# A change to a kernel

A Trainium2 kernel in Tile for eight cores. Each change is traced through the code before it is run; then its result is given, and at the end why.

## The inputs

From the reference program:

~~~python
kernel_name = 'mk_adaln_d1_jaxref_r8_b30915'
~~~

The reference program's inputs, by name, type and shape, before any split over the cores:

~~~text
L0_attn_x: bfloat16 [4, 256, 256]
L0_attn_Wq: bfloat16 [256, 2048]
L0_attn_Wk: bfloat16 [256, 512]
L0_attn_Wv: bfloat16 [256, 512]
L0_attn_Wo: bfloat16 [2048, 256]
L0_ffn_gate_w: bfloat16 [16, 256]
L0_ffn_sgate_w: bfloat16 [1, 256]
L0_ffn_w13: bfloat16 [16, 352, 256]
L0_ffn_w2: bfloat16 [16, 256, 176]
L0_ffn_shared_gate_up_w: bfloat16 [1408, 256]
L0_ffn_shared_down_w: bfloat16 [256, 704]
L0_c: bfloat16 [4, 256]
L0_wmod: bfloat16 [256, 1536]
~~~

## The kernel

This version passes the check below. Lines that stand in the diff are not repeated here, as marked.

~~~python
import ml_dtypes
import numpy as np
from concourse import mybir, bass
from concourse.libnrt import PhysicalAddress, get_dma_mask_from_physical, logical_to_physical_core_id
BF = mybir.dt.bfloat16
F = mybir.dt.float32
ALU = mybir.AluOpType
ACT = mybir.ActivationFunctionType
AX = mybir.AxisListType
PSUM = bass.MemoryType.PSUM
POOL = mybir.EngineType.Pool
def input_shard_spec():
    b = ("core_a", "core_b")
    return {
        "L0_attn_x": (b, None, None),
        "L0_c": (b, None),
        "L0_attn_Wq": (None, "hbm"),
        "L0_attn_Wk": (None, "hbm"),
        "L0_attn_Wv": (None, "hbm"),
        "L0_attn_Wo": ("hbm", None),
        "L0_ffn_w13": ("hbm", None, None),
        "L0_ffn_w2": ("hbm", None, None),
        "L0_ffn_shared_down_w": (None, "hbm"),
    }
def _peer(arm, rank):
# ... lines 26 to 42 stand in the diff
            sel[par, par * 8 + p // 16, p] = 1.0
# ... lines 44 to 217 stand in the diff
                    if j < 11:
                        T.transpose(p[:, jj, hh * 128:(hh + 1) * 128], w2c[:, hh, j::11], ident)
# ... lines 220 to 385 stand in the diff
~~~

## The check

Each version is built for the chip and then run in the instruction-level simulator with its race detector on. The run must end, and the outputs must be finite and agree with the reference within bounds. A version can fail by a data race, a semaphore race, a deadlock, NaN or inf, wrong values, a read of memory that it has not written, or a refusal by the build. The simulator fills memory that was never written with NaN and refuses most reads of bytes that still belong to an earlier tile. Tile gives a tile its slot at its first write; tiles of one tag take their slots in the order in which the code first writes them, while other ready work may be reordered; a deadlock over slots is found when the kernel is built. The race detector takes semaphore waits and drains, with what follows from them, as order. Queue order serves between TensorE's matmuls and transposes, except in the row-tile case below; on another engine it does not order a compute instruction's write after an earlier compute instruction's read, whatever the distance. It also counts as data races, when nothing orders them, two engines on one PSUM bank and 32-partition quadrant, reads included; two matmuls from different row tiles of one tiling mode into one bank and quadrant; and two Pool instructions in which different Q7 cores both read or both write the same 16 partitions, the cores being counted from each operand's start partition. A wait on an engine's compute instruction covers its earlier compute instructions. Most reads of SBUF or PSUM bytes last written under another tensor's name are refused, padding included.

## Change 1, to the kernel above

~~~diff
--- before.py
+++ after.py
@@ -26,17 +26,20 @@
     lg = arm.logical - arm.logical % 8 + rank
     ph = logical_to_physical_core_id(lg, arm.node_id_4 & 1, trn_type="TRN2")
     return PhysicalAddress.from_phys(ph), get_dma_mask_from_physical(arm.pa.phys, ph)
+PE, DVE, SPE, ACTE = mybir.EngineType.PE, mybir.EngineType.DVE, mybir.EngineType.SP, mybir.EngineType.Activation
+def _peer_mask(arm, r):
+    base = arm.logical - arm.logical % 8
+    src = logical_to_physical_core_id(base + r, arm.node_id_4 & 1, trn_type="TRN2")
+    dst = logical_to_physical_core_id(base, arm.node_id_4 & 1, trn_type="TRN2")
+    return get_dma_mask_from_physical(src, dst)
 def _consts():
     d, s = 128, 256
     inv = 1.0 / (10000.0 ** (np.arange(0, d, 2, dtype=np.float32) / d))
     fr = np.arange(s, dtype=np.float32)[:, None] * inv[None, :]
     emb = np.concatenate([fr, fr], axis=1).T
-    cos, sin = np.cos(emb), np.sin(emb)
     ident = np.eye(128)
     mask = np.where(np.arange(128)[None, :] > np.arange(128)[:, None], -1e30, 0.0)
-    sgn = np.where(np.arange(128) < 64, -1.0, 1.0)[:, None]
-    sc = d ** -0.5
-    tab = np.concatenate([ident, mask, cos, sin, cos * sc, sin * sgn * sc, sin * sc, -cos * sgn * sc], axis=1)
+    tab = np.concatenate([ident, mask, np.cos(emb), np.sin(emb)], axis=1)
     sel = np.zeros((2, 17, 256), np.float32)
     for par in range(2):
         for p in range(128):
@@ -44,174 +47,257 @@
         sel[par, 16, 128:] = 1.0
     return tab.astype(ml_dtypes.bfloat16), sel.astype(ml_dtypes.bfloat16)
 def kernel(tc, ins, outs):
+    with tc.manual_schedule(engines={PE, DVE, SPE, ACTE, POOL}):
+        _body(tc, ins, outs)
+def _body(tc, ins, outs):
     nc = tc.nc
     V, S, G, T, SP = nc.vector, nc.scalar, nc.gpsimd, nc.tensor, nc.sync
     tab_np, sel_np = _consts()
     tab_d = nc.inline_tensor(tab_np, name="ctab")
     sel_d = nc.inline_tensor(sel_np, name="csel")
-    par = SP.partition_id() % 2
     out = outs[0]
+    SC = 128 ** -0.5
     with tc.tile_pool(name="w", bufs=1) as wp, \
          tc.tile_pool(name="k", bufs=2) as kp, \
          tc.tile_pool(name="ps", bufs=1, space=PSUM) as pp:
-        def ps(shape, dt=F, tag="a", bufs=4):
-            return pp.tile(shape, dt, name="ps_" + tag, tag=tag, bufs=bufs)
-        x_sb = wp.tile([128, 2, 256], BF, name="x_sb")
+        BUFS = {"a": 3, "t": 2, "o": 1, "m": 1, "acc": 1}
+        def ps(shape, dt=F, tag="a"):
+            return pp.tile(shape, dt, name="ps_" + tag, tag=tag, bufs=BUFS[tag])
+        def sb(shape, dt, name):
+            return wp.tile(shape, dt, name=name)
+        x_sb = sb([128, 2, 256], BF, "x_sb")
         SP.dma_start(out=x_sb[:], in_=ins["L0_attn_x"][0].rearrange("(n p) d -> p n d", p=128))
-        tab = wp.tile([128, 1792], BF, name="tab")
-        S.dma_start(out=tab[:, 0:256], in_=tab_d[:, 0:256])
-        c_sb = wp.tile([128, 2], BF, name="c_sb")
+        c_sb = sb([128, 2], BF, "c_sb")
         with nc.allow_non_contiguous_dma(reason="256 values, hidden on partitions"):
             S.dma_start(out=c_sb[:], in_=ins["L0_c"][0].rearrange("(k p) -> p k", p=128))
         wm_d = ins["L0_wmod"][:, :].rearrange("(k p) n -> p k n", p=128)
-        wm = wp.tile([128, 2, 1536], BF, name="wm")
+        wm = sb([128, 2, 1536], BF, "wm")
         SP.dma_start(out=wm[:, :, 0:512], in_=wm_d[:, :, 0:512])
-        def wload(name, cols):
-            t = wp.tile([128, 2, cols], BF, name=name)
-            return t
-        wk, wv, wq = wload("wk", 256), wload("wv", 256), wload("wq", 1024)
+        im = sb([128, 256], BF, "im")
+        S.dma_start(out=im[:], in_=tab_d[:, 0:256])
+        wk, wv, wq = sb([128, 2, 256], BF, "wk"), sb([128, 2, 256], BF, "wv"), sb([128, 2, 1024], BF, "wq")
         SP.dma_start(out=wk[:], in_=ins["L0_attn_Wk"][:, :].rearrange("(k p) n -> p k n", p=128))
-        S.dma_start(out=tab[:, 256:1792], in_=tab_d[:, 256:1792])
+        tk = sb([128, 2, 2, 256], BF, "tk")
+        S.dma_start(out=tk[:, 0], in_=tab_d[:, 256:768].rearrange("p (c t) -> p c t", c=2))
         wq_d = ins["L0_attn_Wq"][:, :].rearrange("(k p) n -> p k n", p=128)
         SP.dma_start(out=wq[:, :, 0:512], in_=wq_d[:, :, 0:512])
         SP.dma_start(out=wv[:], in_=ins["L0_attn_Wv"][:, :].rearrange("(k p) n -> p k n", p=128))
         SP.dma_start(out=wq[:, :, 512:1024], in_=wq_d[:, :, 512:1024])
-        wo = wp.tile([128, 8, 256], BF, name="wo")
+        SP.dma_start(out=wm[:, :, 512:1536], in_=wm_d[:, :, 512:1536])
+        wo = sb([128, 8, 256], BF, "wo")
         SP.dma_start(out=wo[:], in_=ins["L0_attn_Wo"][:, :].rearrange("(h p) n -> p h n", p=128))
-        SP.dma_start(out=wm[:, :, 512:1536], in_=wm_d[:, :, 512:1536])
-        gate_sb = wp.tile([17, 256], BF, name="gate_sb")
+        par = SP.partition_id() % 2
+        w13T = sb([128, 2, 2816], BF, "w13T")
+        SP.dma_start_transpose(out=w13T[:], in_=ins["L0_ffn_w13"][:, :, :].flatten_outer_dims())
+        sguT = sb([128, 2, 2, 352], BF, "sguT")
+        sgu_d = ins["L0_ffn_shared_gate_up_w"]
+        for gu in range(2):
+            SP.dma_start_transpose(out=sguT[:, :, gu, :], in_=sgu_d[bass.ds(par * 352 + gu * 704, 352), :])
+        gate_sb = sb([17, 256], BF, "gate_sb")
         SP.dma_start(out=gate_sb[0:16, :], in_=ins["L0_ffn_gate_w"][:, :])
         SP.dma_start(out=gate_sb[16:17, :], in_=ins["L0_ffn_sgate_w"][:, :])
-        sel = wp.tile([17, 256], BF, name="sel")
+        w2n = sb([128, 8, 2, 176], BF, "w2n")
+        SP.dma_start(out=w2n[:], in_=ins["L0_ffn_w2"][:, :, :].rearrange("e (p n) i -> p e n i", n=2))
+        sdn = sb([128, 2, 352], BF, "sdn")
+        SP.dma_start(out=sdn[:], in_=ins["L0_ffn_shared_down_w"][:, :].rearrange("(p n) i -> p n i", n=2))
+        sel = sb([17, 256], BF, "sel")
         SP.dma_start(out=sel[:], in_=sel_d[bass.ds(par, 1), :, :].rearrange("o e p -> (o e) p"))
-        w2n = wp.tile([128, 8, 2, 176], BF, name="w2n")
-        SP.dma_start(out=w2n[:], in_=ins["L0_ffn_w2"][:, :, :].rearrange("e (p n) i -> p e n i", n=2))
-        w2c = wp.tile([128, 2, 1408], BF, name="w2c")
-        for n in range(2):
-            G.tensor_copy(w2c[:, n, :].rearrange("p (e i) -> p e i", e=8), w2n[:, :, n, :])
-        sdn = wp.tile([128, 2, 352], BF, name="sdn")
-        SP.dma_start(out=sdn[:], in_=ins["L0_ffn_shared_down_w"][:, :].rearrange("(p n) i -> p n i", n=2))
-        w13T = wp.tile([128, 2, 2816], BF, name="w13T")
-        w13P = wp.tile([128, 2, 2, 1408], BF, name="w13P")
-        sguT = wp.tile([128, 2, 2, 352], BF, name="sguT")
-        sgu_d = ins["L0_ffn_shared_gate_up_w"]
-        SP.dma_start_transpose(out=w13T[:], in_=ins["L0_ffn_w13"][:, :, :].flatten_outer_dims())
-        for gu in range(2):
-            SP.dma_start_transpose(out=sguT[:, :, gu, :], in_=sgu_d[bass.ds(par * 352 + gu * 704, 352), :])
-        for k in range(2):
-            G.tensor_copy(w13P[:, k].rearrange("p g (e i) -> p g e i", e=8),
-                          w13T[:, k, :].rearrange("p (e g i) -> p g e i", e=8, g=2))
-        ident = tab[:, 0:128]
-        mask = tab[:, 128:256]
-        cs_q = tab[:, 256:768].rearrange("p (c t) -> p c t", c=2)
-        cs_k1 = tab[:, 768:1280].rearrange("p (c t) -> p c t", c=2)
-        cs_k2 = tab[:, 1280:1792].rearrange("p (c t) -> p c t", c=2)
-        recv1 = [wp.tile([128, 256], BF, name=f"recv1_{t}") for t in range(2)]
-        recv2 = [wp.tile([128, 8, 256], BF, name=f"recv2_{t}") for t in range(2)]
+        ident = im[:, 0:128]
+        mask = im[:, 128:256]
+        warm = sb([128, 512], BF, "warm")
+        V.memset(warm[:], 0.0)
+        pw_ = ps([128, 512], F, "acc")
+        for _ in range(9):
+            T.matmul(pw_[:], lhsT=warm[:, 0:128], rhs=warm[:], start=True, stop=True)
+        mhalf = sb([128, 2], F, "mhalf")
+        G.memset(mhalf[:], -0.5)
+        ebase = sb([128, 16], F, "ebase")
+        G.memset(ebase[:], float(np.e))
+        sgn = sb([128, 2], F, "sgn")
+        G.memset(sgn[0:64, 0:1], -1.0)
+        G.memset(sgn[64:128, 0:1], 1.0)
+        G.memset(sgn[0:64, 1:2], 1.0)
+        G.memset(sgn[64:128, 1:2], -1.0)
+        recv1 = [sb([128, 256], BF, f"recv1_{t}") for t in range(2)]
+        recv2 = [sb([128, 8, 256], BF, f"recv2_{t}") for t in range(2)]
         for t in range(2):
-            G.memset(recv2[t][:], 0.0)
-        identf = wp.tile([128, 128], F, name="identf")
-        V.tensor_copy(identf[:], ident)
-        mhalf = wp.tile([128, 1], F, name="mhalf")
-        G.memset(mhalf[:], -0.5)
-        def layernorm(src, dst_ap, name):
-            st = kp.tile([128, 6], F, name=name + "st")
-            V.bn_stats(st[:], src)
-            mv = kp.tile([128, 2], F, name=name + "mv")
-            V.bn_aggr(mv[:], st[:])
-            rs = kp.tile([128, 1], F, name=name + "rs")
-            ve = kp.tile([128, 1], F, name=name + "ve")
-            G.tensor_scalar(ve[:], mv[:, 1:2], 1e-5, None, ALU.add)
-            G.tensor_tensor(rs[:], ve[:], mhalf[:], ALU.pow)
-            V.tensor_scalar(dst_ap, src, mv[:, 0:1], rs[:], ALU.subtract, ALU.mult)
-        def modulate_T(xh, hT, t, s1, s0):
-            p = ps([128, 2, 128], F, "t", 2)
+            V.memset(recv2[t][:], 0.0)
+        def lnorm(srcs, outs_, name):
+            n = len(srcs)
+            mv = kp.tile([128, n, 2], F, name=name + "mv")
+            for i, s_ in enumerate(srcs):
+                st = kp.tile([128, 6], F, name=name + f"st{i}")
+                V.bn_stats(st[:], s_)
+                V.bn_aggr(mv[:, i, :], st[:])
+            ve = kp.tile([128, n], F, name=name + "ve")
+            V.tensor_scalar(ve[:], mv[:, :, 1], 1e-5, None, ALU.add)
+            rs = kp.tile([128, n], F, name=name + "rs")
+            G.tensor_tensor(rs[:], ve[:], mhalf[:, 0:n], ALU.pow)
+            for i, s_ in enumerate(srcs):
+                V.tensor_scalar(outs_[i], s_, mv[:, i, 0:1], rs[:, i:i + 1], ALU.subtract, ALU.mult)
+        def modulate_T(xh, hT, t, s1, s0, tag):
+            p = ps([128, 2, 128], F, tag)
             for k in range(2):
                 T.transpose(p[:, k, :], xh[:, k * 128:(k + 1) * 128], identf[:])
-            for k in range(2):
-                V.tensor_scalar(hT[:, k, t * 128:(t + 1) * 128], p[:, k, :], s1[:, k:k + 1], s0[:, k:k + 1], ALU.mult, ALU.add)
-        th = wp.tile([128, 2], F, name="th")
+            V.tensor_scalar(hT[:, 0, t * 128:(t + 1) * 128], p[:, 0, :], s1[:, 0:1], s0[:, 0:1], ALU.mult, ALU.add)
+            S.activation(hT[:, 1, t * 128:(t + 1) * 128], p[:, 1, :], ACT.Identity, bias=s0[:, 1:2], scale=s1[:, 1:2])
+        th = sb([128, 2], F, "th")
         S.activation(th[:], c_sb[:], ACT.Tanh, scale=0.5)
-        sc2 = wp.tile([128, 2], F, name="sc2")
-        V.scalar_tensor_tensor(sc2[:], th[:], 1.0, c_sb[:], ALU.add, ALU.mult)
-        V.tensor_scalar(sc2[:], sc2[:], 0.5, None, ALU.mult)
-        scb = wp.tile([128, 2, 2], BF, name="scb")
+        ch = sb([128, 2], F, "ch")
+        G.tensor_scalar(ch[:], c_sb[:], 0.5, None, ALU.mult)
+        identf = sb([128, 128], F, "identf")
+        xh = [sb([128, 256], F, f"xh{t}") for t in range(2)]
+        sc2 = sb([128, 2], F, "sc2")
+        scb = sb([128, 2, 2], BF, "scb")
+        mv = sb([128, 2, 2], F, "l1mv")
+        for i in range(2):
+            st = kp.tile([128, 6], F, name="l1st")
+            V.bn_stats(st[:], x_sb[:, i, :])
+            V.bn_aggr(mv[:, i, :], st[:])
+        ve = sb([128, 2], F, "l1ve")
+        V.tensor_scalar(ve[:], mv[:, :, 1], 1e-5, None, ALU.add)
+        rs = sb([128, 2], F, "l1rs")
+        G.tensor_tensor(rs[:], ve[:], mhalf[:], ALU.pow)
+        V.tensor_copy(identf[:], ident)
+        V.scalar_tensor_tensor(sc2[:], th[:], 1.0, ch[:], ALU.add, ALU.mult)
         V.tensor_copy(scb[:, 0, :], sc2[:])
         V.tensor_tensor(scb[:, 1, :], sc2[:], scb[:, 0, :], ALU.subtract)
-        scr = wp.tile([128, 2, 2, 128], BF, name="scr")
-        V.tensor_copy(scr[:], scb[:].unsqueeze(3).to_broadcast([128, 2, 2, 128]))
+        for i in range(2):
+            V.tensor_scalar(xh[i][:], x_sb[:, i, :], mv[:, i, 0:1], rs[:, i:i + 1], ALU.subtract, ALU.mult)
         kz = [(k, z) for k in range(2) for z in range(2)]
-        def modcols(base, name):
-            p = ps([128, 4], F, "a")
+        def modcols(base, name, tag):
+            p = ps([128, 4], F, tag)
             for j in range(4):
                 for k, z in kz:
                     T.matmul(p[:, j:j + 1], lhsT=wm[:, k, base + j * 128: base + (j + 1) * 128], rhs=scb[:, z, k:k + 1], start=(k + z == 0), stop=(k + z == 2))
-            m = wp.tile([128, 4], F, name=name)
+            m = sb([128, 4], F, name)
             V.tensor_copy(m[:, 0:2], p[:, 0:2])
             V.tensor_scalar(m[:, 2:4], p[:, 2:4], 1.0, None, ALU.add)
             return m
-        xh = [kp.tile([128, 256], F, name=f"xh{t}") for t in range(2)]
+        G.tensor_scalar(tk[:, 1, 0, :], tk[:, 0, 1, :], sgn[:, 0:1], None, ALU.mult)
+        G.tensor_scalar(tk[:, 1, 1, :], tk[:, 0, 0, :], sgn[:, 1:2], None, ALU.mult)
+        scr = sb([128, 2, 2, 128], BF, "scr")
+        m1 = modcols(0, "mod1", "m")
+        hT = sb([128, 2, 256], BF, "hT")
         for t in range(2):
-            layernorm(x_sb[:, t, :], xh[t][:], f"l1{t}")
-        m1 = modcols(0, "mod1")
-        hT = wp.tile([128, 2, 256], BF, name="hT")
-        for t in range(2):
-            modulate_T(xh[t], hT, t, m1[:, 2:4], m1[:, 0:2])
-        k1 = [wp.tile([128, 256], BF, name=f"k1_{j}") for j in range(2)]
-        k2 = [wp.tile([128, 256], BF, name=f"k2_{j}") for j in range(2)]
-        for j in range(2):
-            p = ps([128, 2, 256])
+            modulate_T(xh[t], hT, t, m1[:, 2:4], m1[:, 0:2], "t")
+        kk = [sb([128, 2, 256], BF, f"kk{h}") for h in range(2)]
+        v_sb = sb([128, 2, 256], BF, "v_sb")
+        ab = {}
+        oT = sb([128, 2, 8, 128], BF, "oT")
+        tab_k = tk[:].rearrange("p u c t -> p c u t")
+        def Kp(h, t):
+            ts = slice(t * 128, (t + 1) * 128)
+            p = ps([128, 2, 128], F, "a")
             for k in range(2):
-                T.matmul(p[:, 0, :], lhsT=wk[:, k, j * 128:(j + 1) * 128], rhs=hT[:, k, :], start=(k == 0), stop=(k == 1))
+                T.matmul(p[:, 0, :], lhsT=wk[:, k, h * 128:(h + 1) * 128], rhs=hT[:, k, ts], start=(k == 0), stop=(k == 1))
             for k in range(2):
                 for half in range(2):
-                    T.matmul(p[half * 64:(half + 1) * 64, 1, :], lhsT=wk[:, k, j * 128 + (1 - half) * 64: j * 128 + (2 - half) * 64], rhs=hT[:, k, :], start=(k == 0), stop=(k == 1), tile_position=(0, half * 64))
-            for dst, cs in ((k1[j], cs_k1), (k2[j], cs_k2)):
-                tmp = kp.tile([128, 2, 256], F, name="ktmp")
-                V.tensor_tensor(tmp[:], p[:], cs, ALU.mult)
-                V.tensor_tensor(dst[:], tmp[:, 0, :], tmp[:, 1, :], ALU.add)
-        v_sb = wp.tile([128, 2, 256], BF, name="v_sb")
-        p = ps([128, 2, 256])
-        for t in range(2):
+                    T.matmul(p[half * 64:(half + 1) * 64, 1, :], lhsT=wk[:, k, h * 128 + (1 - half) * 64: h * 128 + (2 - half) * 64], rhs=hT[:, k, ts], start=(k == 0), stop=(k == 1), tile_position=(0, half * 64))
+            tmp = kp.tile([128, 2, 2, 128], F, name="ktmp")
+            V.scalar_tensor_tensor(tmp[:], p[:].unsqueeze(1).to_broadcast([128, 2, 2, 128]), SC, tab_k[:, :, :, ts], ALU.mult, ALU.mult)
+            G.tensor_tensor(kk[h][:, :, ts], tmp[:, :, 0, :], tmp[:, :, 1, :], ALU.add)
+        qps = {}
+        def Qpe(t, g):
+            p = ps([128, 4, 128], F, "a")
+            for i in range(4):
+                h = g * 4 + i
+                for k in range(2):
+                    T.matmul(p[:, i, :], lhsT=wq[:, k, h * 128:(h + 1) * 128], rhs=hT[:, k, t * 128:(t + 1) * 128], start=(k == 0), stop=(k == 1))
+            qps[t, g] = p
+        def Qab(t, g):
+            a = sb([128, 4, 2, 128], BF, f"ab{t}{g}")
+            V.tensor_tensor(a[:], qps[t, g][:].unsqueeze(2).to_broadcast([128, 4, 2, 128]),
+                            tk[:, 0, :, t * 128:(t + 1) * 128].unsqueeze(1).to_broadcast([128, 4, 2, 128]), ALU.mult)
+            ab[t, g] = a
+        def Vp():
+            p = ps([128, 2, 256], F, "o")
+            for t in range(2):
+                for k in range(2):
+                    T.matmul(p[:, t, :], lhsT=hT[:, k, t * 128:(t + 1) * 128], rhs=wv[:, k, :], start=(k == 0), stop=(k == 1))
+            S.copy(v_sb[:], p[:])
+        st_ = {}
+        def Sc(t, g, h0=0):
+            w = 128 * (t + 1)
+            n = 4 // (t + 1)
+            if h0 == 0:
+                st_[t, g] = (sb([128, 4, w], BF, f"pr{t}{g}"), sb([128, 4], F, f"nm{t}{g}"), sb([128, 4], F, f"ss{t}{g}"))
+            pr, nm, ss = st_[t, g]
+            sp_ = ps([128, n, w], F, "a")
+            for i in range(n):
+                for ci in range(2):
+                    T.matmul(sp_[:, i, :], lhsT=ab[t, g][:, h0 + i, ci, :], rhs=kk[g][:, ci, 0:w], start=(ci == 0), stop=False)
+                T.matmul(sp_[:, i, t * 128:w], lhsT=ident, rhs=mask, start=False, stop=True)
+            V.tensor_reduce(nm[:, h0:h0 + n], sp_[:], AX.X, ALU.max, negate=True)
+            for i in range(n):
+                h = h0 + i
+                S.activation(pr[:, h, :], sp_[:, i, :], ACT.Exp, bias=nm[:, h:h + 1], scale=1.0, accum_out=ss[:, h:h + 1])
+        dg = {}
+        def Dg(t, g):
+            pr, nm, ss = st_[t, g]
+            rc = sb([128, 4], BF, f"rc{t}{g}")
+            with nc.allow_low_precision(reason="probabilities are bf16"):
+                V.reciprocal(rc[:], ss[:])
+            d = sb([128, 4, 128], BF, f"dg{t}{g}")
+            G.tensor_tensor(d[:], ident.unsqueeze(1).to_broadcast([128, 4, 128]), rc[:].unsqueeze(2).to_broadcast([128, 4, 128]), ALU.mult)
+            dg[t, g] = d
+        pts = {}
+        def PT(t, g, kb, eng=None):
+            pr = st_[t, g][0]
+            p = ps([128, 4, 128], F, "t")
+            for h in range(4):
+                T.matmul(p[:, h, :], lhsT=pr[:, h, kb * 128:(kb + 1) * 128], rhs=dg[t, g][:, h, :], start=True, stop=True)
+            o = sb([128, 4, 128], BF, f"pts{t}{g}{kb}")
+            if eng is V:
+                V.tensor_copy(o[:], p[:])
+            else:
+                S.copy(o[:], p[:])
+            pts[t, g, kb] = o
+        def O(t, g, eng=None):
+            p = ps([128, 4, 128], F, "o")
+            for kb in range(t + 1):
+                T.matmul(p[:], lhsT=v_sb[:, kb, g * 128:(g + 1) * 128], rhs=pts[t, g, kb][:], start=(kb == 0), stop=(kb == t))
+            d = oT[:, t, g * 4:(g + 1) * 4, :]
+            if eng is V:
+                V.tensor_copy(d, p[:])
+            else:
+                S.copy(d, p[:])
+        gB = sb([128, 2, 256], F, "gB")
+        def gates():
+            G.tensor_copy(scr[:], scb[:].unsqueeze(3).to_broadcast([128, 2, 2, 128]))
+            p = ps([128, 2, 256], F, "m")
+            for gi, base in enumerate((512, 1280)):
+                for k, z in kz:
+                    T.matmul(p[:, gi, :], lhsT=scr[:, z, k, :], rhs=wm[:, k, base:base + 256], start=(k + z == 0), stop=(k + z == 2))
+            gx = sb([128, 2, 256], F, "gx")
+            S.activation(gx[:], p[:], ACT.Copy, scale=2.0)
+            return gx
+        def gates2(gx):
+            cl, sg_ = sb([128, 2, 256], F, "gcl"), sb([128, 2, 256], F, "gsg")
+            for gi in range(2):
+                G.tensor_scalar(cl[:, gi], gx[:, gi], -0.5, 0.5, ALU.max, ALU.min)
+                G.tensor_scalar(sg_[:, gi], gx[:, gi], 0.0, 0.5, ALU.is_ge, ALU.subtract)
+                G.tensor_tensor(cl[:, gi], gx[:, gi], cl[:, gi], ALU.subtract)
+                G.tensor_tensor(gB[:, gi], cl[:, gi], sg_[:, gi], ALU.add)
+        gateT = sb([128, 2, 17], BF, "gateT")
+        def gate_T():
+            p = ps([128, 2, 32], BF, "m")
             for k in range(2):
-                T.matmul(p[:, t, :], lhsT=hT[:, k, t * 128:(t + 1) * 128], rhs=wv[:, k, :], start=(k == 0), stop=(k == 1))
-        S.copy(v_sb[:], p[:])
-        ab = [wp.tile([128, 4, 2, 256], BF, name=f"ab{g}") for g in range(2)]
-        for g in range(2):
-            for hp in range(2):
-                p = ps([128, 2, 256])
-                for i in range(2):
-                    h = g * 4 + hp * 2 + i
-                    for k in range(2):
-                        T.matmul(p[:, i, :], lhsT=wq[:, k, h * 128:(h + 1) * 128], rhs=hT[:, k, :], start=(k == 0), stop=(k == 1))
-                V.tensor_tensor(ab[g][:, hp * 2:hp * 2 + 2],
-                                p[:].unsqueeze(2).to_broadcast([128, 2, 2, 256]),
-                                cs_q.unsqueeze(1).to_broadcast([128, 2, 2, 256]), ALU.mult)
-        m2 = modcols(768, "mod2")
-        gB = []
-        for gi, base in enumerate((512, 1280)):
-            p = ps([128, 256])
-            for k, z in kz:
-                T.matmul(p[:], lhsT=scr[:, z, k, :], rhs=wm[:, k, base:base + 256], start=(k + z == 0), stop=(k + z == 2))
-            gx = kp.tile([128, 256], F, name="gx")
-            S.copy(gx[:], p[:])
-            sg_ = kp.tile([128, 256], F, name="gsgn")
-            G.tensor_scalar(sg_[:], gx[:], 0.0, 2.0, ALU.is_ge, ALU.mult)
-            G.tensor_scalar(sg_[:], sg_[:], -1.0, None, ALU.add)
-            G.tensor_tensor(gx[:], gx[:], sg_[:], ALU.mult)
-            G.tensor_scalar(gx[:], gx[:], 0.25, None, ALU.max)
-            g_ = wp.tile([128, 256], F, name=f"gB{gi}")
-            G.tensor_tensor(g_[:], gx[:], sg_[:], ALU.mult)
-            gB.append(g_)
-        p = ps([128, 2, 32], BF, "t", 2)
-        for k in range(2):
-            T.transpose(p[:, k, 0:17], gate_sb[:, k * 128:(k + 1) * 128], ident[0:17, 0:17])
-        gateT = wp.tile([128, 2, 17], BF, name="gateT")
-        V.tensor_copy(gateT[:], p[:, :, 0:17])
-        w2T = wp.tile([128, 14, 256], BF, name="w2T")
-        for j0 in range(0, 14, 4):
+                T.transpose(p[:, k, 0:17], gate_sb[:, k * 128:(k + 1) * 128], ident[0:17, 0:17])
+            V.tensor_copy(gateT[:], p[:, :, 0:17])
+        w13P = sb([128, 2, 2, 1408], BF, "w13P")
+        def compact13(k, gu, eng):
+            o = w13P[:, k, gu, :].rearrange("p (e i) -> p e i", e=8)
+            i = w13T[:, k, :].rearrange("p (e g i) -> p e g i", e=8, g=2)[:, :, gu, :]
+            (eng.copy if eng is S else eng.tensor_copy)(o, i)
+        w2c = sb([128, 2, 1408], BF, "w2c")
+        def compact2(n, eng):
+            o = w2c[:, n, :].rearrange("p (e i) -> p e i", e=8)
+            (eng.copy if eng is S else eng.tensor_copy)(o, w2n[:, :, n, :])
+        w2T = sb([128, 14, 256], BF, "w2T")
+        def w2tr(j0, eng, tag="t"):
             n = min(4, 14 - j0)
-            p = ps([128, 4, 256], BF, "t", 2)
+            p = ps([128, 4, 256], BF, tag)
             for jj in range(n):
                 j = j0 + jj
                 for hh in range(2):
@@ -220,166 +306,218 @@
                     else:
                         c0, c1 = (j - 11) * 128, min(352, (j - 10) * 128)
                         T.transpose(p[0:c1 - c0, jj, hh * 128:(hh + 1) * 128], sdn[:, hh, c0:c1], ident)
+            cp = eng.copy if eng is S else eng.tensor_copy
             if j0 + n < 14:
-                V.tensor_copy(w2T[:, j0:j0 + n, :], p[:, 0:n, :])
+                cp(w2T[:, j0:j0 + n, :], p[:, 0:n, :])
             else:
-                V.tensor_copy(w2T[:, j0:j0 + 1, :], p[:, 0:1, :])
-                V.tensor_copy(w2T[0:96, j0 + 1:j0 + 2, :], p[0:96, 1:2, :])
-        oT = wp.tile([128, 8, 2, 128], BF, name="oT")
-        x1 = [wp.tile([128, 256], F, name=f"x1_{t}") for t in range(2)]
-        h2T = wp.tile([128, 2, 256], BF, name="h2T")
+                cp(w2T[:, j0:j0 + 1, :], p[:, 0:1, :])
+                cp(w2T[0:96, j0 + 1:j0 + 2, :], p[0:96, 1:2, :])
+        part = [sb([128, 256], BF, f"part{t}") for t in range(2)]
+        xp = [sb([128, 256], F, f"xp{t}") for t in range(2)]
+        x1 = [sb([128, 256], F, f"x1_{t}") for t in range(2)]
+        h2T = sb([128, 2, 256], BF, "h2T")
+        y = [sb([128, 256], BF, f"y{t}") for t in range(2)]
+        def Wo(t):
+            p = ps([128, 256], F, "o")
+            for h in range(8):
+                T.matmul(p[:], lhsT=oT[:, t, h, :], rhs=wo[:, h, :], start=(h == 0), stop=(h == 7))
+            V.scalar_tensor_tensor(part[t][:], p[:], 0.5, gB[:, 0], ALU.mult, ALU.mult)
+        pmask = [0]
+        def send1(cc, t):
+            for arm in tc.SwitchCoreId([POOL], n=256):
+                pa, m = _peer(arm, (arm.logical % 8) ^ 1)
+                pmask[0] = bin(m).count("1")
+                cc.remote_dma(recv1[t][:], part[t][:], remote_sem=cc.sems[t], pid=pa.pnc, routing_id=pa.rid, dma_engine_mask=m)
+            V.tensor_tensor(xp[t][:], part[t][:], x_sb[:, t, :], ALU.add)
+        def wait1(cc, t):
+            cc.wait_inc(cc.sems[t], pmask[0], acquire=[recv1[t][:]])
+        def mid(t):
+            V.tensor_tensor(x1[t][:], xp[t][:], recv1[t][:], ALU.add)
+            xh2 = sb([128, 256], F, f"xh2{t}")
+            lnorm([x1[t][:]], [xh2[:]], f"l2{t}")
+            modulate_T(xh2, h2T, t, m2[:, 2:4], m2[:, 0:2], "m")
+        cB = {}
+        def router_a(t):
+            p = ps([128, 17], F, "m")
+            for k in range(2):
+                T.matmul(p[:], lhsT=h2T[:, k, t * 128:(t + 1) * 128], rhs=gateT[:, k, :], start=(k == 0), stop=(k == 1))
+            m8 = sb([128, 8], F, f"m8{t}")
+            V.max(m8[:], p[:, 0:16])
+            d = sb([128, 16], F, f"rd{t}")
+            V.tensor_scalar(d[:], p[:, 0:16], m8[:, 0:1], None, ALU.subtract)
+            e = sb([128, 16], F, f"re{t}")
+            G.tensor_tensor(e[:], ebase[:], d[:], ALU.pow)
+            sg_ = sb([128, 1], F, f"rsg{t}")
+            S.activation(sg_[:], p[:, 16:17], ACT.Tanh, scale=0.5)
+            V.memset(m8[:, 4:8], 3.0e38)
+            lg = sb([128, 16], F, f"rl{t}")
+            V.tensor_copy(lg[:], p[:, 0:16])
+            rep = sb([128, 16], F, f"rr{t}")
+            V.match_replace(rep[:], m8[:], lg[:], -3.0e38)
+            V.tensor_tensor(rep[:], rep[:], lg[:], ALU.not_equal)
+            es = sb([128, 1], F, f"res{t}")
+            V.tensor_reduce(es[:], e[:], AX.X, ALU.add)
+            V.reciprocal(es[:], es[:])
+            cf = sb([128, 17], BF, f"cf{t}")
+            V.scalar_tensor_tensor(cf[:, 0:16], e[:], es[:], rep[:], ALU.mult, ALU.mult)
+            V.tensor_scalar(cf[:, 16:17], sg_[:], 0.5, 0.5, ALU.mult, ALU.add)
+            return cf
+        def router_b(t, cf):
+            pc = ps([17, 128], BF, "m")
+            T.transpose(pc[:], cf[:], ident)
+            cT = sb([17, 128], BF, f"cT{t}")
+            S.copy(cT[:], pc[:])
+            pb = ps([128, 2, 128], F, "m")
+            for i in range(2):
+                T.matmul(pb[:, i, :], lhsT=sel[:, i * 128:(i + 1) * 128], rhs=cT[:], start=True, stop=True)
+            c_ = sb([128, 2, 128], BF, f"cB{t}")
+            S.copy(c_[:], pb[:])
+            cB[t] = c_
+        mm = [sb([128, 14, 128], BF, f"mm{t}") for t in range(2)]
+        hh_ = [sb([128, 14, 128], BF, f"hh{t}") for t in range(2)]
+        def gu(t, j0):
+            pg = ps([128, 2, 2, 128], F, "a" if (j0 // 2) % 2 == 0 else "t")
+            for jj in range(2):
+                j = j0 + jj
+                for g_ in range(2):
+                    for k in range(2):
+                        if j < 11:
+                            w_ = w13P[:, k, g_, j::11]
+                            o_ = pg[:, g_, jj, :]
+                        else:
+                            c0, c1 = (j - 11) * 128, min(352, (j - 10) * 128)
+                            w_ = sguT[:, k, g_, c0:c1]
+                            o_ = pg[0:c1 - c0, g_, jj, :]
+                        T.matmul(o_, lhsT=w_, rhs=h2T[:, k, t * 128:(t + 1) * 128], start=(k == 0), stop=(k == 1))
+            sg = kp.tile([128, 2, 128], BF, name="sg", bufs=3)
+            for a, b, r in [(0, 2, 128)] if j0 + 1 < 13 else [(0, 1, 128), (1, 2, 96)]:
+                S.activation(sg[0:r, a:b], pg[0:r, 0, a:b], ACT.Silu)
+                V.tensor_tensor(mm[t][0:r, j0 + a:j0 + b], pg[0:r, 1, a:b], sg[0:r, a:b], ALU.mult)
+        def coef(t, a, b):
+            i = 0 if a < 11 else 1
+            r = 96 if a == 13 else 128
+            V.tensor_tensor(hh_[t][0:r, a:b], mm[t][0:r, a:b], cB[t][0:r, i:i + 1, :].to_broadcast([r, b - a, 128]), ALU.mult)
+        accs = {}
+        def down(t, a, b):
+            if a == 0:
+                accs[t] = ps([128, 256], F, "acc")
+            for j in range(a, b):
+                r = 96 if j == 13 else 128
+                T.matmul(accs[t][:], lhsT=hh_[t][0:r, j, :], rhs=w2T[0:r, j, :].rearrange("p (n q) -> p q n", n=2), start=(j == 0), stop=(j == 13))
+        def fin(t):
+            yt = sb([128, 256], F, f"yt{t}")
+            V.scalar_tensor_tensor(yt[:], accs[t][:], 0.5, gB[:, 1], ALU.mult, ALU.mult)
+            V.scalar_tensor_tensor(y[t][:], x1[t][:], 0.5, yt[:], ALU.mult, ALU.add)
+        def send2(cc, t):
+            for arm in tc.SwitchCoreId([POOL], n=256):
+                me = arm.logical % 8
+                pa, m = _peer(arm, 0)
+                cc.remote_dma(recv2[t][:, me, :], y[t][:], remote_sem=cc.sems[2 + t], pid=pa.pnc, routing_id=pa.rid, dma_engine_mask=m)
+                if me == 0 and t == 1:
+                    wait2(cc, arm, t)
+        def wait2(cc, arm, t):
+            tot = sum(bin(_peer_mask(arm, r)).count("1") for r in range(8))
+            cc.wait_inc(cc.sems[2 + t], tot, acquire=[recv2[t][:]])
+        def store(t):
+            for b0 in (0, 2):
+                o = sb([128, 2, 256], BF, f"o{t}{b0}")
+                V.tensor_tensor(o[:], recv2[t][:, 2 * b0:2 * b0 + 4:2, :], recv2[t][:, 2 * b0 + 1:2 * b0 + 4:2, :], ALU.add)
+                SP.dma_start(out=out[b0:b0 + 2, t * 128:(t + 1) * 128, :].rearrange("b p d -> p b d"), in_=o[:])
+        Kp(0, 0)
+        Qpe(0, 0)
+        Qab(0, 0)
+        Kp(1, 0)
+        Qpe(0, 1)
+        Sc(0, 0)
+        Vp()
+        Qab(0, 1)
+        Sc(0, 1)
+        Kp(0, 1)
+        Dg(0, 0)
+        Qpe(1, 0)
+        Qab(1, 0)
+        PT(0, 0, 0)
+        gx = gates()
+        Sc(1, 0, 0)
+        Dg(0, 1)
+        O(0, 0)
+        gates2(gx)
+        m2 = modcols(768, "mod2", "m")
+        Kp(1, 1)
+        Sc(1, 0, 2)
+        PT(0, 1, 0)
+        Qpe(1, 1)
+        Qab(1, 1)
+        O(0, 1)
+        Sc(1, 1, 0)
+        Dg(1, 0)
+        Wo(0)
         with tc.collective(replica_groups=[list(range(8))], shared_outs=[r[:] for r in recv1 + recv2], sems=4) as cc:
-            def attention(t):
-                nk = t + 1
-                for g in range(2):
-                    w = 128 * nk
-                    hpb = 4 // nk
-                    pr = kp.tile([128, 4, w], BF, name=f"pr{t}")
-                    nm = kp.tile([128, 4], F, name="nm")
-                    ssum = kp.tile([128, 4], F, name="ssum")
-                    for h0 in range(0, 4, hpb):
-                        sp_ = ps([128, hpb, w])
-                        for i in range(hpb):
-                            h = h0 + i
-                            for ci, kk in ((0, k1[g]), (1, k2[g])):
-                                T.matmul(sp_[:, i, :], lhsT=ab[g][:, h, ci, t * 128:(t + 1) * 128], rhs=kk[:, 0:w], start=(ci == 0), stop=False)
-                            T.matmul(sp_[:, i, t * 128:w], lhsT=ident, rhs=mask, start=False, stop=True)
-                        V.tensor_reduce(nm[:, h0:h0 + hpb], sp_[:], AX.X, ALU.max, negate=True)
-                        for i in range(hpb):
-                            h = h0 + i
-                            S.activation(pr[:, h, :], sp_[:, i, :], ACT.Exp, bias=nm[:, h:h + 1], scale=1.0, accum_out=ssum[:, h:h + 1])
-                    rc = kp.tile([128, 4], F, name="rc")
-                    V.reciprocal(rc[:], ssum[:])
-                    rb = kp.tile([128, 4], BF, name="rb")
-                    V.tensor_copy(rb[:], rc[:])
-                    V.tensor_tensor(pr[:], pr[:], rb[:].unsqueeze(2).to_broadcast([128, 4, w]), ALU.mult)
-                    pt = ps([128, nk, 4, 128], BF, "t", 2)
-                    for kb_ in range(nk):
-                        for h in range(4):
-                            T.transpose(pt[:, kb_, h, :], pr[:, h, kb_ * 128:(kb_ + 1) * 128], ident)
-                    pts = kp.tile([128, nk, 4, 128], BF, name=f"pts{t}")
-                    V.tensor_copy(pts[:], pt[:])
-                    po = ps([128, 4, 128], F, "o", 1)
-                    for kb_ in range(nk):
-                        T.matmul(po[:], lhsT=v_sb[:, kb_, g * 128:(g + 1) * 128], rhs=pts[:, kb_], start=(kb_ == 0), stop=(kb_ == nk - 1))
-                    S.copy(oT[:, g * 4:(g + 1) * 4, t, :], po[:])
-                pw = ps([128, 256], F, "o", 1)
-                for h in range(8):
-                    T.matmul(pw[:], lhsT=oT[:, h, t, :], rhs=wo[:, h, :], start=(h == 0), stop=(h == 7))
-                part = wp.tile([128, 256], BF, name=f"part{t}")
-                S.copy(part[:], pw[:])
-                for arm in tc.SwitchCoreId([POOL], n=256):
-                    pa, m = _peer(arm, (arm.logical % 8) ^ 1)
-                    cc.remote_dma(recv1[t][:], part[:], remote_sem=cc.sems[t], pid=pa.pnc, routing_id=pa.rid, dma_engine_mask=m)
-                cc.wait_inc(cc.sems[t], bin(m).count("1"), acquire=[recv1[t][:]])
-                return part
-            def mid(t, part):
-                s_ = kp.tile([128, 256], F, name="xsum")
-                V.tensor_tensor(s_[:], part[:], recv1[t][:], ALU.add)
-                V.tensor_tensor(s_[:], s_[:], gB[0][:], ALU.mult)
-                V.tensor_tensor(x1[t][:], s_[:], x_sb[:, t, :], ALU.add)
-                xh2 = kp.tile([128, 256], F, name="xh2")
-                layernorm(x1[t][:], xh2[:], "l2")
-                modulate_T(xh2, h2T, t, m2[:, 2:4], m2[:, 0:2])
-            def router(t):
-                p = ps([128, 17])
-                for k in range(2):
-                    T.matmul(p[:], lhsT=h2T[:, k, t * 128:(t + 1) * 128], rhs=gateT[:, k, :], start=(k == 0), stop=(k == 1))
-                lg = kp.tile([128, 17], F, name="lg")
-                V.tensor_copy(lg[:], p[:])
-                m8 = kp.tile([128, 8], F, name="m8")
-                V.max(m8[:], lg[:, 0:16])
-                ng = kp.tile([128, 1], F, name="ng")
-                V.tensor_scalar(ng[:], m8[:, 0:1], -1.0, None, ALU.mult)
-                V.memset(m8[:, 4:8], 3.0e38)
-                rep = kp.tile([128, 16], F, name="rep")
-                V.match_replace(rep[:], m8[:], lg[:, 0:16], -3.0e38)
-                e = kp.tile([128, 17], F, name="e")
-                es = kp.tile([128, 1], F, name="es")
-                S.activation(e[:, 0:16], lg[:, 0:16], ACT.Exp, bias=ng[:], scale=1.0, accum_out=es[:])
-                S.activation(e[:, 16:17], lg[:, 16:17], ACT.Exp, scale=-1.0)
-                ri = kp.tile([128, 1], F, name="ri")
-                V.reciprocal(ri[:], es[:])
-                V.tensor_tensor(rep[:], rep[:], lg[:, 0:16], ALU.not_equal)
-                cf = kp.tile([128, 17], BF, name="cf")
-                V.scalar_tensor_tensor(cf[:, 0:16], e[:, 0:16], ri[:], rep[:], ALU.mult, ALU.mult)
-                V.tensor_scalar(e[:, 16:17], e[:, 16:17], 1.0, None, ALU.add)
-                V.reciprocal(e[:, 16:17], e[:, 16:17])
-                V.tensor_copy(cf[:, 16:17], e[:, 16:17])
-                pc = ps([17, 128], BF, "t", 2)
-                T.transpose(pc[:], cf[:], ident)
-                cT = kp.tile([17, 128], BF, name="cT")
-                V.tensor_copy(cT[:], pc[:])
-                pb = ps([128, 2, 128])
-                for i in range(2):
-                    T.matmul(pb[:, i, :], lhsT=sel[:, i * 128:(i + 1) * 128], rhs=cT[:], start=True, stop=True)
-                cB = kp.tile([128, 2, 128], BF, name="cB")
-                S.copy(cB[:], pb[:])
-                return cB
-            def moe(t, cB):
-                acc = ps([128, 256], F, "acc", 1)
-                for j0 in range(0, 14, 2):
-                    pg = ps([128, 2, 2, 128])
-                    rows = 128
-                    for gu in range(2):
-                        for jj in range(2):
-                            j = j0 + jj
-                            for k in range(2):
-                                if j < 11:
-                                    w_ = w13P[:, k, gu, j::11]
-                                    o_ = pg[:, gu, jj, :]
-                                else:
-                                    c0, c1 = (j - 11) * 128, min(352, (j - 10) * 128)
-                                    w_ = sguT[:, k, gu, c0:c1]
-                                    o_ = pg[0:c1 - c0, gu, jj, :]
-                                T.matmul(o_, lhsT=w_, rhs=h2T[:, k, t * 128:(t + 1) * 128], start=(k == 0), stop=(k == 1))
-                    sg = kp.tile([128, 2, 128], BF, name="sg")
-                    mm = kp.tile([128, 2, 128], BF, name="mm")
-                    groups = [(0, 2, 128)] if j0 + 1 < 13 else [(0, 1, 128), (1, 2, 96)]
-                    for a, b, r in groups:
-                        S.activation(sg[0:r, a:b], pg[0:r, 0, a:b], ACT.Silu)
-                        V.tensor_tensor(mm[0:r, a:b], pg[0:r, 1, a:b], sg[0:r, a:b], ALU.mult)
-                    hh_ = kp.tile([128, 2, 128], BF, name="hh")
-                    for jj in range(2):
-                        j = j0 + jj
-                        r = 96 if j == 13 else 128
-                        if j0 + 1 < 11 or j0 >= 12:
-                            if jj == 0 and j0 + 1 < 11:
-                                V.tensor_tensor(hh_[:], mm[:], cB[:, 0:1, :].to_broadcast([128, 2, 128]), ALU.mult)
-                            elif j0 >= 12:
-                                V.tensor_tensor(hh_[0:r, jj], mm[0:r, jj], cB[0:r, 1], ALU.mult)
-                        else:
-                            V.tensor_tensor(hh_[:, jj], mm[:, jj], cB[:, 0 if j < 11 else 1], ALU.mult)
-                    for jj in range(2):
-                        j = j0 + jj
-                        r = 96 if j == 13 else 128
-                        T.matmul(acc[:], lhsT=hh_[0:r, jj, :], rhs=w2T[0:r, j, :].rearrange("p (n q) -> p q n", n=2), start=(j == 0), stop=(j == 13))
-                y = wp.tile([128, 256], BF, name=f"y{t}")
-                yt = kp.tile([128, 256], F, name="yt")
-                V.tensor_tensor(yt[:], acc[:], gB[1][:], ALU.mult)
-                V.scalar_tensor_tensor(y[:], x1[t][:], 0.5, yt[:], ALU.mult, ALU.add)
-                tot = 0
-                for r in range(8):
-                    tot += 16 if r < 4 else 8
-                for arm in tc.SwitchCoreId([POOL], n=256):
-                    me = arm.logical % 8
-                    pa, m = _peer(arm, 0)
-                    cc.remote_dma(recv2[t][:, me, :], y[:], remote_sem=cc.sems[2 + t], pid=pa.pnc, routing_id=pa.rid, dma_engine_mask=m)
-                    if me == 0:
-                        tot = sum(bin(_peer_mask(arm, r)).count("1") for r in range(8))
-                        cc.wait_inc(cc.sems[2 + t], tot, acquire=[recv2[t][:]])
-                o = wp.tile([128, 4, 256], BF, name=f"o{t}")
-                V.tensor_tensor(o[:], recv2[t][:, 0::2, :], recv2[t][:, 1::2, :], ALU.add)
-                SP.dma_start(out=out[:, t * 128:(t + 1) * 128, :].rearrange("b p d -> p b d"), in_=o[:])
-            parts = [attention(t) for t in range(2)]
-            cBs = []
-            for t in range(2):
-                mid(t, parts[t])
-                cBs.append(router(t))
-            for t in range(2):
-                moe(t, cBs[t])
-def _peer_mask(arm, r):
-    base = arm.logical - arm.logical % 8
-    src = logical_to_physical_core_id(base + r, arm.node_id_4 & 1, trn_type="TRN2")
-    dst = logical_to_physical_core_id(base, arm.node_id_4 & 1, trn_type="TRN2")
-    return get_dma_mask_from_physical(src, dst)
+            send1(cc, 0)
+            Sc(1, 1, 2)
+            gate_T()
+            PT(1, 0, 0)
+            PT(1, 0, 1, V)
+            compact13(0, 0, V)
+            compact13(0, 1, V)
+            Dg(1, 1)
+            O(1, 0)
+            wait1(cc, 0)
+            compact13(1, 0, G)
+            mid(0)
+            compact13(1, 1, G)
+            PT(1, 1, 0)
+            PT(1, 1, 1, V)
+            O(1, 1)
+            Wo(1)
+            send1(cc, 1)
+            cf0 = router_a(0)
+            compact2(0, G)
+            compact2(1, S)
+            wait1(cc, 1)
+            gu(0, 0)
+            gu(0, 2)
+            mid(1)
+            router_b(0, cf0)
+            gu(0, 4)
+            gu(0, 6)
+            cf1 = router_a(1)
+            w2tr(0, S)
+            coef(0, 0, 4)
+            gu(0, 8)
+            w2tr(4, S)
+            coef(0, 4, 8)
+            router_b(1, cf1)
+            gu(0, 10)
+            w2tr(8, S)
+            gu(0, 12)
+            w2tr(12, S)
+            coef(0, 8, 11)
+            coef(0, 11, 13)
+            coef(0, 13, 14)
+            down(0, 0, 8)
+            gu(1, 0)
+            down(0, 8, 14)
+            gu(1, 2)
+            fin(0)
+            send2(cc, 0)
+            coef(1, 0, 4)
+            gu(1, 4)
+            gu(1, 6)
+            down(1, 0, 4)
+            coef(1, 4, 8)
+            for arm in tc.SwitchCoreId([POOL], n=256):
+                if arm.logical % 8 == 0:
+                    wait2(cc, arm, 0)
+            gu(1, 8)
+            gu(1, 10)
+            down(1, 4, 8)
+            coef(1, 8, 11)
+            store(0)
+            gu(1, 12)
+            coef(1, 11, 13)
+            coef(1, 13, 14)
+            down(1, 8, 14)
+            fin(1)
+            send2(cc, 1)
+            store(1)
~~~

### Trace

1. Hunks, in order.
   - Constants: table cut to ident, mask, cos, sin (768 columns); `_peer_mask` moved up; engine names added.
   - Body: runs under `tc.manual_schedule`. PSUM tags are a=3, t=2, o=1, m=1, acc=1, eight banks.
   - Loads reordered on SP; `im` and `tk` replace `tab`.
   - Setup: PE warm-up into `acc`; Pool memsets of `mhalf`, `ebase` and four pieces of `sgn`; V memsets of `recv2`.
   - Attention split into `Kp, Qpe, Qab, Vp, Sc, Dg, PT, O`, with normalisation through a diagonal.
   - Gates doubled and applied before the send.
   - Compaction and transposes as functions.
   - Collective: same four semaphores, new issue order; router with pow and tanh; MoE through `mm`, `hh_`; store in halves.

2. Rotary table. `tk[:, 0]` is cos, sin from columns 256:768. `tk[:,1,0]` is sin times `sgn[:,0]`, which is -1 below partition 64 and +1 above. `tk[:,1,1]` is cos times `sgn[:,1]`, the opposite sign. With `tab_k` as (c, u, t), c=0 gives p0·cos + p1·sin·sgn and c=1 gives p0·sin - p1·cos·sgn, each times SC. The removed columns held the same four products.

3. Is the `Kp` operand legal? `tmp` is contiguous, and the broadcast `p` folds to two free dimensions. `tab_k[:, :, :, ts]` has steps 256, 512, 1 and cannot fold: three dimensions in a `scalar_tensor_tensor` that also carries an immediate. The Trainium skill (DVE scalar operands) gives three 3-D patterns for the tensor-tensor layout and says that layout has no immediate. It does not state the limit for this instruction, so a refusal here stays possible and unproved.

4. Slots of tag a, in PE order: `Kp(0,0)` slot 0, `Qpe(0,0)` 1, `Kp(1,0)` 2, `Qpe(0,1)` 0, `Sc(0,0)` 1, `Sc(0,1)` 2, `Kp(0,1)` 0. The last reuse needs `Qab(0,1)`, written before `Sc(0,1)` and waiting on no later PE work. Middle: `Sc(1,0,0)` is [128,2,256] fp32, exactly 2 KiB, and its reduce and Exp follow at once. End: `gu(1,12)` takes t, since (12//2)%2 is 0 — corrected in step 5.

5. For j0=12, 12//2 is 6, even, so the tag is a; j0=2, 6, 10 take t. Each `gu` contains its readers. Tag o runs Vp, O, O, Wo, O, O, Wo, each evacuated in its own function. Tag m runs m1, gates, m2, gate_T, then mid and router pieces, also self-contained. `acc` is warm-up, then `accs[0]`, then `accs[1]`, whose first write at `down(1,0,4)` stands after `fin(0)`. No slot cycle appears.

6. PSUM sharing. In `modulate_T`, V reads `p[:,0]` and S reads `p[:,1]`, one 1 KiB tile in one bank. Could they meet? Tile serialises any same-bank pair of two engines within a tensor, so they are ordered. `router_a` has the same shape: V max, S tanh, V copy on one tile. In `gu`, V also depends on `sg`. Column halves in `Kp` lie in different quadrants, and all row tiles start at 0.

7. Pool memsets, with a core count. `G.memset(ebase[:], ...)` starts at partition 0, so cores 4-7 write partitions 64-127. After it and `G.memset(sgn[0:64, 0:1], -1.0)` comes `G.memset(sgn[64:128, 0:1], 1.0)`. Cores are counted from the operand's start partition, so this one puts cores 0-3 on partitions 64-127: core 0 writes 64-79, which core 4 writes for `ebase`. What orders the two? They share no tile, so no data dependency produces a wait. The Trainium skill (GPSIMD reference) says consecutive Pool instructions are no barrier between Q7 cores and that a semaphore wait is needed where one reads partitions that a different core wrote in the preceding one.

8. Do they need common bytes? The check names the same 16 partitions and counts reads against reads, so it is worded by partitions and cores rather than addresses. `ebase` against `sgn[64:128]` fits it. Another pair follows: `ch`, a full-height Pool write, comes after `sgn[64:128, 1:2]`; its own input is `c_sb`, loaded by DMA, which orders no memset. The `tk` multiplications depend on `sgn`, but later. The removed Pool operations printed were all full height from partition 0, so this mapping is new. Whether the builder adds a wait by itself is not shown.

9. Gates. `gx`=2g; gx - clamp(gx, ±0.5) + (±0.5) gives 2g beyond ±0.5 and ±0.5 inside, twice the old value. `Wo` and `fin` multiply by 0.5, which restores it.

10. Softmax. `PT` computes pr transposed times diag(1/ss), keys on partitions, as `O` needs. `rc` in bf16 stands under `allow_low_precision`. `oT` is written at [t, head] and read as `oT[:, t, h, :]`.

11. Router and MoE. e to the power (logit - max) equals the old Exp; `d` reads `m8[:,0:1]`, and only columns 4:8 are overwritten. 0.5·tanh(x/2)+0.5 is the sigmoid. Coefficient ranges 0-4, 4-8, 8-11, 11-13, 13-14 cover all 14, with 96 rows for j=13. `compact13` covers all four (k, gu) pairs, and `w2T` is filled before `down(0,0,8)`.

12. Collective. Pool sends t=0 before waiting on `sems[0]`, likewise t=1, so peers cannot block each other. Core 0 waits on `sems[2]` before `store(0)` and on `sems[3]` inside `send2(cc,1)`. Slices 0:4:2 with 1:4:2, then 4:8:2 with 5:8:2, pair the eight senders.

13. Weighing. Arithmetic, slots and semaphores hold. The upper-half `sgn` memsets beside full-height Pool writes are the fault met first, with no wait visible between them, so a data race is forecast. The three-dimensional operand of step 3 is a weaker alternative. A builder that orders Pool cores by itself would leave a pass.

Verdict before the run: it fails with a data race (chance of passing: 40 in 100).

### Result

The version was refused by the build.

~~~text
AssertionError: scalar_tensor_tensor: in1 lowers to [[1024, 128], [256, 2], [512, 2], [1, 128]], which has 3 free dimensions of more than one element; the compiler back end takes at most two besides the partition dimension (contiguous dimensions merge: slice or rearrange the operand so that they do, or issue one scalar_tensor_tensor per outer index) (the compiler back end: "ScalarTensorTensor instruction requires 2D or 3D inputs")
~~~

## Trying a fix

Step 3 found this. The 1024 is the partition step of `tk`; 256, 512 and 1 step c, u and t in `tab_k[:, :, :, ts]`, counts 2, 2 and 128. Issuing one instruction per c leaves 512 and 1, two free dimensions, and keeps the SC factor.

~~~diff
--- before.py
+++ after.py
@@ -196,5 +196,6 @@
                     T.matmul(p[half * 64:(half + 1) * 64, 1, :], lhsT=wk[:, k, h * 128 + (1 - half) * 64: h * 128 + (2 - half) * 64], rhs=hT[:, k, ts], start=(k == 0), stop=(k == 1), tile_position=(0, half * 64))
             tmp = kp.tile([128, 2, 2, 128], F, name="ktmp")
-            V.scalar_tensor_tensor(tmp[:], p[:].unsqueeze(1).to_broadcast([128, 2, 2, 128]), SC, tab_k[:, :, :, ts], ALU.mult, ALU.mult)
+            for c in range(2):
+                V.scalar_tensor_tensor(tmp[:, c], p[:], SC, tab_k[:, c, :, ts], ALU.mult, ALU.mult)
             G.tensor_tensor(kk[h][:, :, ts], tmp[:, :, 0, :], tmp[:, :, 1, :], ALU.add)
         qps = {}
~~~

Each half of `tmp` and all of `p` are contiguous, and `tab_k[:, c, :, ts]` has two free dimensions, so the refusal closes with the same four products. No tile or semaphore is added. The refusal may have hidden the Pool race of steps 7 and 8: `sgn[64:128, 0:1]` puts cores 0-3 on partitions that cores 4-7 write for `ebase`. That possible race outweighs the rest and holds the chance below even. Chance of passing: 35 in 100.

The patched version passed the check.

The run confirms that the refusal is gone and that no other fault which the check reports stood behind it; the patched version was not run on a chip. The Pool race that the forecast weighed was not reported, which does not show what orders those memsets. The patch cures the fault. It gives up the single instruction: each `Kp` call now issues two multiplies. Laying `tk` out with c before u would let the two merge instead.

## Why change 1 failed

The deciding rule comes from the message: the compiler back end takes at most two free dimensions of more than one element in a `scalar_tensor_tensor` operand, counted after contiguous dimensions merge. Before the change two things protected these lines. The multiply was a `V.tensor_tensor` without a scalar, and its table `cs_k1` or `cs_k2` was a contiguous block of `tab` with `SC` already in it, so no rearranged slice was needed.

On a chip. The build refuses this version, so no program exists and nothing reaches a chip.

The trace in hindsight. Step 3 found the right operand and the fact that it does not fold, then left the refusal "possible and unproved". The cited Trainium skill line concerns the tensor-tensor layout and sets no limit for the scalar form, so the limit itself comes from the message. Step 13 was wrong to call the memsets the fault met first and the operand the weaker alternative: a build refusal precedes any race.

Step 4 put `gu(1,12)` under t, and step 5 corrected it.

Step 12 took `cc.wait_inc` for a wait made where it is written. As called here it only declares a count: it executes nothing and holds no engine, inside a switch arm too. The waits fall on the later reads of the buffers in `acquire=`, which are the `recv1[t]` read in `mid(t)` and the `recv2[t]` reads in `store(t)`. Its conclusion that peers cannot block each other still holds.

Steps 7 and 8 made a race of `G.memset(sgn[64:128, 0:1], 1.0)`. The core mapping is right: counted from partition 64, core 0 writes 64-79, as core 4 does for `ebase`. Step 7 assumed that no wait separates them. The patched version has the same memsets, and the check reported no race there. What orders them is not printed, so that pass settles nothing about the chip.

To carry over. For any `scalar_tensor_tensor`, write each operand's steps after the rearrange and slice, merge what folds, and count the free dimensions of more than one element that are left against the limit of two.
